# A change to a kernel

A Trainium2 kernel in raw Bass. Each change is traced through the code before it is run; then its result is given, and at the end why.

## The kernel

This version passes the check below. Parts that the changes do not touch are left out, as marked.

~~~python
from contextlib import ExitStack
import numpy as np
import concourse.bass as bass
from concourse import mybir
F32 = mybir.dt.float32
F16 = mybir.dt.float16
I32 = mybir.dt.int32
ALU = mybir.AluOpType
ACT = mybir.ActivationFunctionType
AX = mybir.AxisListType
P = 128
B, N, D = 32, 256, 128
TT = N // P
TILES = B * TT
LN_EPS = 1e-5
QH, KH, DH = 16, 8, 64
G2 = QH // KH
HPG = 4
GROUPS = QH // HPG
QW, KW = QH * DH, KH * DH
# ... lines 21 to 24 left out
NG, EG = 4, 4
# ... lines 26 to 30 left out
BANK = 512
# ... lines 32 to 41 left out
        def sb(name, shape, dt=F32):
            return ctx.enter_context(nc.sbuf_tensor(name, shape, dt))
# ... lines 44 to 46 left out
        self.rs = sb("rs", [P, TILES])
# ... lines 48 to 53 left out
        self.id32 = sb("id32", [P, P])
        self.id16 = sb("id16", [P, P], F16)
RSQRT_MAGIC = float(0x5F3759DF)
def ln_scales(dve, c, s_ln, at, tiles):
    rs, var, tmp, half = (x[:, tiles] for x in (c.rs, c.var, c.tmp, c.half))
# ... lines 59 to 91 left out
        last = dve.tensor_copy(c.mv[:, n * tiles:(n + 1) * tiles, :], c.agg[:, 0:tiles, :])
    last.then_inc(s_st, 1)
def setup(nc, c, ins, loads):
    with ExitStack() as ctx:
        def sb(name, shape, dt=F32):
            return ctx.enter_context(nc.sbuf_tensor(name, shape, dt))
# ... lines 98 to 113 left out
        def _(sp):
# ... lines 115 to 122 left out
        def _(gp):
# ... lines 124 to 130 left out
        def _(act):
# ... lines 132 to 135 left out
        def _(pe):
# ... lines 137 to 149 left out
        def _(dve):
            for l in range(2):
                dve.wait_ge(s_exp, l + 1)
                dve.tensor_scalar(sg[l][:, :], sg[l][:, :], 1.0, None, ALU.add).then_inc(s_sg, 1)
# ... lines 154 to 163 left out
            dve.tensor_scalar(out[:, :, :, 1, :], got[:, :, :, 1, :], 1.0, None, ALU.add)
# ... lines 165 to 172 left out
            dve.scalar_tensor_tensor(out[:, :, :, 2, :], sgn[:, :, :, :], -1.0, mag[:, :, :, :],
                                     ALU.add, ALU.mult).then_inc(s_gate, 1)
            dve.wait_ge(s_gate, 4)
ATTENTION0_LOADS = 6
def attention0_weights(nc, ctx):
    return Weights(nc, ctx, "a", wq=(D, QW), wkv=(D, 2 * KW), wo=(P, KW // P, D), nw=(D, 1), gam=(P, QW + KW),
                   gk=(P, KW))
def attention0_load(sp, w, ins):
    sp.dma_start(w["wq"][:, :], ins["L0_attn_Wq"]).then_inc(w.s_loaded, 16)
    sp.dma_start(w["wkv"][:, :], ins["L0_attn_Wkv"]).then_inc(w.s_loaded, 16)
    sp.dma_start(w["wo"][:, :, :], ins["L0_attn_Wout"].rearrange("(j p) n -> p j n", p=P)).then_inc(w.s_loaded, 16)
    sp.dma_start(w["nw"][:, :], ins["L0_attn_norm_w"].rearrange("(p a) -> p a", a=1)).then_inc(w.s_loaded, 16)
    sp.dma_start(w["gam"][:, 0:QW],
# ... lines 186 to 188 left out
def attention0(nc, c, weights):
    with ExitStack() as ctx:
        def sb(name, shape, dt=F32):
            return ctx.enter_context(nc.sbuf_tensor(name, shape, dt))
        def sem(name):
            return ctx.enter_context(nc.semaphore('a_' + name))
        wq, wkv, wo, nw, gam, gk = (weights[key] for key in ('wq', 'wkv', 'wo', 'nw', 'gam', 'gk'))
        QK = QW + KW
        VW = DH + 2
        heads = QH + KH
        MS = TT * heads
# ... lines 200 to 207 stand in the diff
        xn, hsq = sb('xn', [P, TT, D]), sb('hsq', [D, N])
        hT = [sb(f'hT{k}', [D, N]) for k in range(2)]
# ... lines 210 to 216 stand in the diff
        pr = [sb(f'pr{k}', [P, SC]) for k in range(2)]
        rl = [sb(f'rl{k}', [P, TT, G2]) for k in range(2)]
        on = [sb(f'on{k}', [P, TT, G2, DH]) for k in range(2)]
        as_ = sb('as', [P, TT, KW])
        at = sb('at', [P, KW // P, N])
        og = sb('og', [D, N])
        pS = ctx.enter_context(nc.psum_tensor('a_pS', [P, 3 * BANK], F32))
# ... lines 224 to 231 stand in the diff
        s_qk, s_sq, s_qg, s_ss, s_f, s_qn, s_hi, s_lo = (
            sem(x) for x in ('qk', 'sq', 'qg', 'ss', 'f', 'qn', 'hi', 'lo'))
        s_qt, s_qs, s_kt, s_ks = (sem(x) for x in ('qt', 'qs', 'kt', 'ks'))
        s_k2, s_v, s_va = (sem(x) for x in ('k2', 'v', 'va'))
        s_sc, s_th, s_pr, s_mk, s_pv, s_rl, s_on, s_as = (
            sem(x) for x in ('sc', 'th', 'pr', 'mk', 'pv', 'rl', 'on', 'as'))
        s_aT, s_at, s_o, s_og, s_oT, s_st = (sem(x) for x in ('aT', 'at', 'o', 'og', 'oT', 'st'))
        block = ctx.enter_context(nc.Block())
        @block.sync
        def _(sp):
            for n in range(B):
# ... lines 243 to 255 stand in the diff
        def pe_mean_square(pe, n):
            pe.wait_ge(s_hsq, n + 1)
            for t in range(TT):
# ... lines 259 to 298 stand in the diff
            w = wkv[:, 0:KW] if b == 2 else wq[:, b * BANK:(b + 1) * BANK]
# ... lines 300 to 344 stand in the diff
            if p == 0:
                pe.wait_ge(s_va, 2 * n + 2)
# ... lines 347 to 349 left out
            w, v = pr[g % 2], va[n % 2]
            for gg in range(G2):
                hh = p % 2 * G2 + gg
                for t in range(TT):
                    out = pO[p % 2][:, (t * G2 + gg) * VW:(t * G2 + gg + 1) * VW]
                    pe.matmul(out, w[:, hh * N + t * P:hh * N + (t + 1) * P], v[:, 0, p, :], start=True, stop=t == 0)
                last = pe.matmul(out, w[:, HPG * N + hh * P:HPG * N + (hh + 1) * P], v[:, 1, p, :], start=False, stop=True)
            last.then_inc(s_pv, 1)
# ... lines 358 to 390 stand in the diff
        def pe_out_back(pe, n):
            pe.wait_ge(s_og, n + 1)
            for t in range(TT):
                last = pe.transpose(pW[2][:, t * P:(t + 1) * P], og[:, t * P:(t + 1) * P], c.id32[:, :])
            last.then_inc(s_oT, 1)
        @block.tensor
        def _(pe):
            pe.wait_ge(s_prep, 5)
            for n in range(-3, B + 1):
                if 0 <= n < B:
# ... lines 401 to 459 stand in the diff
            if step == 0:
                dve.wait_ge(c.s_x[(n + 2) // SAMPLES_OF_LOAD], 16)
# ... lines 462 to 465 left out
            elif step == 1:
# ... lines 467 to 471 left out
            elif step == 2:
# ... lines 473 to 475 left out
                last = dve.tensor_scalar(ss[n % 2][:, LN:], ag[:, 0:TT, 1], LN_EPS, None, ALU.add)
# ... lines 477 to 480 left out
        def dve_normalise(dve, n):
            if n >= 2:
                dve.wait_ge(s_f, 9 * (n - 2) + 8)
                dve.wait_ge(s_ln, 4 * (n - 2) + 4)
            if n >= 1:
# ... lines 486 to 492 stand in the diff
            dve.wait_ge(s_ms, n + 1)
            if n >= 2:
                dve.wait_ge(s_f, 9 * n - 9)
            dve.tensor_scalar(ss[n % 2][:, MS:LN], pW[1][:, 0:TT], RMS_EPS, None, ALU.add).then_inc(s_msv, 1)
        def dve_gain(dve, n, m):
            t, b = m // 3, OF_BLOCK[m]
            if m == 0 and n == 0:
                dve.wait_ge(s_gam, 5)
            if n >= 2 and m == 0:
                dve.wait_ge(s_lo, 4 * n - 4)
            dve.wait_ge(s_sq, 6 * n + m + 1)
            cols = slice(b * BANK, (b + 1) * BANK)
            dve.tensor_tensor(qg[n % 2][:, t, cols], pW[BANK_OF[m]][:, :], gam[:, cols], ALU.mult).then_inc(s_qg, 1)
        def dve_sums(dve, n, t):
            dve.wait_ge(s_sq, 6 * n + 3 * (t + 1))
            if t == 0 and n >= 2:
                dve.wait_ge(s_f, 9 * n - 9)
# ... lines 510 to 525 stand in the diff
                dve.wait_ge(s_f, base + 2)
                dve.tensor_tensor(a, a, s, ALU.mult).then_inc(s_f, 1)
                dve.wait_ge(s_f, base + 3)
                dve.scalar_tensor_tensor(b, a, -10.0 / 3.0, a, ALU.add, ALU.mult).then_inc(s_f, 1)
            else:
                dve.wait_ge(s_f, base + 4)
                dve.scalar_tensor_tensor(r, b, 5.0, r, ALU.add, ALU.mult).then_inc(s_f, 1)
# ... lines 533 to 535 left out
                dve.scalar_tensor_tensor(b, a, -0.375 * 0.0703125, r, ALU.mult, ALU.mult).then_inc(s_f, 1)
# ... lines 537 to 549 stand in the diff
            dve.wait_ge(s_pv, 8 * n + p + 1)
            o = pO[p % 2][:, 0:TT * G2 * VW].rearrange('p (t g w) -> p t g w', t=TT, w=VW)
            dve.reciprocal(rl[p % 2][:, :, :], o[:, :, :, DH]).then_inc(s_rl, 1)
            dve.wait_ge(s_rl, 8 * n + p + 1)
# ... lines 554 to 566 stand in the diff
        def dve_measure(dve, n, step):
            measure(dve, c, s_st, n, TT, step)
        @block.vector
        def _(dve):
            first = slice(0, 2 * TT)
# ... lines 572 to 580 left out
            dve.tensor_copy(c.mv[:, first, :], ag[:, :, :]).then_inc(s_in, 1)
# ... lines 582 to 647 stand in the diff
            dve.wait_ge(s_st, 4 * B)
            ln_scales(dve, c, s_in, 3 + LN_STEPS, slice(0, TILES))
        def act_modulate(act, n):
            act.wait_ge(s_xT, n + 1)
            if n >= 2:
                act.wait_ge(s_v, 2 * n - 2)
            act.activation(hT[n % 2][:, :], pW[1][:, 0:N], ACT.Identity, scale=c.mod[:, 0, 1, n:n + 1], bias=c.mod[:, 0, 0, n:n + 1]).then_inc(s_hT, 1)
            act.wait_ge(s_hT, n + 1)
            if n >= 1:
                act.wait_ge(s_ms, n)
            act.activation(hsq[:, :], hT[n % 2][:, :], ACT.Square).then_inc(s_hsq, 1)
        def act_square_qk(act, n, m):
            t, b = m // 3, OF_BLOCK[m]
            act.wait_ge(s_qk, 6 * n + m + 1)
# ... lines 662 to 681 stand in the diff
                act.wait_ge(s_oT, n)
            act.activation(og[:, :], pW[2][:, 0:N], ACT.Copy, scale=c.mod[:, 0, 2, n:n + 1]).then_inc(s_og, 1)
        def act_softmax(act, n, g):
            act.wait_ge(s_sc, 4 * n + g + 1)
            if n or g:
                act.wait_ge(s_pr, 4 * n + g)
            act.activation(th[:, :], pS[:, :], ACT.Tanh, scale=1.0 / SOFTCLAMP).then_inc(s_th, 1)
            act.wait_ge(s_th, 4 * n + g + 1)
            if n or g >= 2:
                act.wait_ge(s_pv, 8 * n + 2 * g - 2)
            act.activation(pr[g % 2][:, :], th[:, :], ACT.Exp, scale=SOFTCLAMP * DH ** (-0.5)).then_inc(s_pr, 1)
        def act_take_heads(act, n, t):
# ... lines 694 to 754 stand in the diff
            for part in (p[:, 0:HPG * N].rearrange('p (h i) -> p h i', i=N)[:, :, 0:P], p[:, HPG * N:].rearrange('p (h i) -> p h i', i=P)):
                last = gp.affine_select(out=part, in_=part, compare_op=ALU.is_ge, fill=0.0, base=0, pattern=[[0, HPG], [1, P]], channel_multiplier=-1)
            last.then_inc(s_mk, 1)
        def gp_sum(gp, n, p):
# ... lines 759 to 762 left out
            gp.tensor_tensor(as_[:, :, p * DH:(p + 1) * DH], o[:, :, 0, :], o[:, :, 1, :], ALU.add).then_inc(s_as, 1)
        @block.gpsimd
        def _(gp):
            gp.memset(ones[:, :], 1.0 / D).then_inc(s_prep, 1)
            for v in va:
                gp.memset(v[:, :, :, DH:VW], 1.0).then_inc(s_prep, 1)
            gp.wait_ge(weights.s_loaded, 16 * ATTENTION0_LOADS)
            gp.tensor_scalar(gam[:, 0:QW], gam[:, 0:QW], 1.0, float(DH) ** 0.5, ALU.add, ALU.mult).then_inc(s_gam, 1)
            gp.tensor_scalar(gk[:, :], gk[:, :], 1.0, None, ALU.add).then_inc(s_gam, 1)
            gp.memset(gam[:, QW:], float(DH) ** 0.5).then_inc(s_gam, 1)
            gp.wait_ge(s_gam, 3)
# ... lines 774 to 780 stand in the diff
                    gp_sum(gp, n - 1, 6)
                    gp_sum(gp, n - 1, 7)
# ... lines 783 to 805 stand in the diff
    return Weights(nc, ctx, "b", un=(P, RT + ST, D), dn=(D, (RT + ST) * P), gn=(E, D), bias=(P, E))
# ... lines 807 to 816 left out
def moe(nc, c, weights, ahead):
    with ExitStack() as ctx:
        def sb(name, shape, dt=F32):
            return ctx.enter_context(nc.sbuf_tensor('b_' + name, shape, dt))
# ... lines 821 to 826 left out
        IT = RT + ST
# ... lines 828 to 832 left out
        sel = sb('sel', [P, RT, P], F16)
        lt4 = sb('lt4', [P, NG, NG])
        xn = sb('xn', [P, T4, D])
        hT = [sb(f'hT{k}', [D, W]) for k in range(2)]
# ... lines 837 to 844 left out
        cwp = sb('cwp', [P, T4, P], F16)
        cwT = [sb(f'cwT{k}', [P, W], F16) for k in range(2)]
        r, q, a = ([sb(f'{x}{k}', [P, W]) for k in range(4)] for x in ('r', 'q', 'a'))
        og = sb('og', [D, W])
        pX, pR, pD, pB = (ctx.enter_context(nc.psum_tensor('b_p' + x, [P, BANK], F32)) for x in 'XRDB')
        pU = [ctx.enter_context(nc.psum_tensor(f'b_pU{k}', [P, BANK], F32)) for k in range(2)]
        pC = [ctx.enter_context(nc.psum_tensor(f'b_pC{k}', [P, BANK], F32)) for k in range(2)]
        s_k, s_km, s_turned, s_taken, s_ln = (sem(x) for x in ('k', 'km', 'turned', 'taken', 'ln'))
        s_xn, s_xT, s_hT, s_lg, s_ex, s_rt, s_cT, s_cw = (
            sem(x) for x in ('xn', 'xT', 'hT', 'lg', 'ex', 'rt', 'cT', 'cw'))
        s_up, s_r, s_sq, s_cb, s_a, s_dn = (sem(x) for x in ('up', 'r', 'sq', 'cb', 'a', 'dn'))
        s_og, s_oT, s_st = (sem(x) for x in ('og', 'oT', 'st'))
# ... lines 857 to 864 left out
        def _(sp):
# ... lines 866 to 919 left out
        def _(pe):
            pe.wait_ge(weights.s_loaded, 16 * MOE_LOADS)
            for m, (_, blocks) in enumerate(turns):
                if m >= len(turn_banks):
                    pe.wait_ge(s_taken, m - len(turn_banks) + 1)
                at = 0
# ... lines 926 to 969 left out
        def dve_normalise(dve, n):
            if n >= 1:
                dve.wait_ge(s_xT, n)
            for t in range(T4):
                last = normalise(dve, c, xn[:, t, :], n * T4 + t)
            last.then_inc(s_xn, 1)
# ... lines 976 to 997 left out
        def dve_group_ranks(dve, n):
# ... lines 999 to 1011 left out
            every = [x[:, :, :].rearrange('p t (g e) -> p (t g) e', e=EG) for x in (mk, sc)]
# ... lines 1013 to 1049 left out
        def dve_add(dve, n):
            dve.wait_ge(s_oT, n + 1)
            add_to_x(dve, c, s_st, n, T4, pB[:, :])
# ... lines 1053 to 1055 left out
        def _(dve):
# ... lines 1057 to 1099 left out
        def act_modulate(act, n):
            if n >= 2:
                act.wait_ge(s_up, IT * (n - 1))
            act.wait_ge(s_xT, n + 1)
            for m in range(S2):
                last = act.activation(hT[n % 2][:, m * N:(m + 1) * N], pX[:, m * N:(m + 1) * N], ACT.Identity, scale=c.mod[:, 0, 4, n * S2 + m:n * S2 + m + 1], bias=c.mod[:, 0, 3, n * S2 + m:n * S2 + m + 1])
            last.then_inc(s_hT, 1)
# ... lines 1107 to 1114 left out
        def act_square(act, n, u):
            act.wait_ge(s_r, IT * n + u + 1)
            j = u - ST
            if u < ST:
                to = a[(IT * n + u) % 4]
                if n >= 1:
                    act.wait_ge(s_dn, IT * n + u - 3)
            else:
                to = q[j % 4]
# ... lines 1124 to 1139 left out
        def _(act):
# ... lines 1141 to 1168 left out
        def _(gp):
# ... lines 1170 to 1193 left out
def attention1_weights(nc, ctx):
    HD = H1 * DC
    return Weights(nc, ctx, "c", dq=(D, LAT), dkv=(D, LAT), up=(LAT, 3 * HD + H1 * DR), kr=(D, DR), wo=(HD, D),
                   tab=(P, 2 * N))
def attention1_load(sp, w, ins):
    HD = H1 * DC
# ... lines 1200 to 1208 left out
def attention1(nc, c, weights, ahead):
    with ExitStack() as ctx:
        def sb(name, shape, dt=F32):
            return ctx.enter_context(nc.sbuf_tensor('c_' + name, shape, dt))
        def sem(name):
            return ctx.enter_context(nc.semaphore('c_' + name))
        HD = H1 * DC
        VW = 32
# ... lines 1217 to 1222 left out
        xn, hT = sb('xn', [P, TT, D]), sb('hT', [D, N])
        qk = sb('qk', [P, groups, 2 * N])
        va = [sb(f'va{k}', [P, TT, H1, VW]) for k in range(3)]
# ... lines 1226 to 1228 left out
        an, at, og = sb('an', [P, TT, H1, DC]), sb('at', [HD, N]), sb('og', [D, N])
        pS = ctx.enter_context(nc.psum_tensor('c_pS', [P, HPG, BANK], F32))
        pA, pB, pC, pD = (ctx.enter_context(nc.psum_tensor('c_p' + x, [P, BANK], F32)) for x in 'ABCD')
        s_turned, s_taken, s_wm, s_ws, s_wr, s_z, s_ln = (
            sem(x) for x in ('turned', 'taken', 'wm', 'ws', 'wr', 'z', 'ln'))
        s_xn, s_xT, s_hT, s_qk, s_ev, s_v, s_va = (sem(x) for x in ('xn', 'xT', 'hT', 'qk', 'ev', 'v', 'va'))
        s_sc, s_ex, s_cl, s_mk, s_pv, s_vu = (sem(x) for x in ('sc', 'ex', 'cl', 'mk', 'pv', 'vu'))
        s_aT, s_rl, s_nm, s_bT, s_at, s_o, s_og, s_oT, s_st = (
# ... lines 1237 to 1257 left out
        def pe_values(pe, n):
            if n >= 1:
                pe.wait_ge(s_ev, 4 * n)
            for t in range(TT):
                last = pe.matmul(pB[:, t * HD:(t + 1) * HD], hT[:, t * P:(t + 1) * P], wv[:, :], start=True, stop=True)
            last.then_inc(s_v, 1)
# ... lines 1264 to 1274 left out
        def pe_weighted_values(pe, n, half):
# ... lines 1276 to 1288 left out
        def pe_heads_back(pe, n, t):
            if t == 0:
                pe.wait_ge(s_vu, 2 * n + 2)
                if n >= 1:
                    pe.wait_ge(s_st, 4 * n - 3)
            else:
                pe.wait_ge(s_nm, 2 * n + 1)
            for g in range(groups):
                last = pe.transpose(pD[:, g * P:(g + 1) * P], vu[n % 2][:, g, t * P:(t + 1) * P], c.id32[:, :])
            last.then_inc(s_aT, 1)
# ... lines 1299 to 1312 left out
        def _(pe):
# ... lines 1314 to 1371 left out
        def dve_normalise(dve, n, t):
            dve.wait_ge(s_aT, 2 * n + t + 1)
            heads = pD[:, :].rearrange('p (h w) -> p h w', w=VW)
            if n >= 1:
                dve.wait_ge(s_nm, 2 * n)
            dve.reciprocal(rl[:, t, :], heads[:, :, DC]).then_inc(s_rl, 1)
            dve.wait_ge(s_rl, 2 * n + t + 1)
            if n >= 1:
                dve.wait_ge(s_bT, n)
            dve.tensor_tensor(an[:, t, :, :], heads[:, :, 0:DC], rl[:, t, :].unsqueeze(2).broadcast_to((P, H1, DC)), ALU.mult).then_inc(s_nm, 1)
        def dve_add(dve, n):
            dve.wait_ge(s_oT, n + 1)
            add_to_x(dve, c, s_st, n, TT, pD[:, 0:N])
# ... lines 1385 to 1387 left out
        def _(dve):
# ... lines 1389 to 1435 left out
        def act_modulate(act, n):
            act.wait_ge(s_xT, n + 1)
            if n >= 1:
                act.wait_ge(s_qk, 4 * n)
            act.activation(hT[:, :], pA[:, 0:N], ACT.Identity, scale=c.mod[:, 1, 1, n:n + 1], bias=c.mod[:, 1, 0, n:n + 1]).then_inc(s_hT, 1)
# ... lines 1441 to 1450 left out
        def act_take_heads(act, n):
            act.wait_ge(s_bT, n + 1)
            if n >= 1:
                act.wait_ge(s_o, n)
            act.activation(at[:, :], pD[:, 0:N], ACT.Copy).then_inc(s_at, 1)
# ... lines 1456 to 1506 left out
def mlp_weights(nc, ctx):
# ... lines 1508 to 1510 left out
    for key in ("w1", "w2", "h1", "h2", "w3"):
        w.tensors[key + "16"] = ctx.enter_context(nc.sbuf_tensor(f"d_{key}16", list(w[key].shape), F16))
# ... lines 1513 to 1525 left out
def mlp(nc, c, weights, s_halved, out):
    with ExitStack() as ctx:
        def sb(name, shape, dt=F32):
            return ctx.enter_context(nc.sbuf_tensor('d_' + name, shape, dt))
# ... lines 1530 to 1551 left out
        pA, pB, pD, pX = (ctx.enter_context(nc.psum_tensor('d_p' + x, [P, BANK], F32)) for x in 'ABDX')
# ... lines 1553 to 1558 left out
        s_xn, s_xT, s_hf, s_hh, s_hx = (sem(x) for x in ('xn', 'xT', 'hf', 'hh', 'hx'))
        s_in, s_th, s_gf, s_uf, s_uh, s_a1 = (sem(x) for x in ('in', 'th', 'gf', 'uf', 'uh', 'a1'))
        s_m2, s_g2, s_h2, s_a2, s_m3, s_g3, s_h3, s_a3 = (sem(x) for x in ('m2', 'g2', 'h2', 'a2', 'm3', 'g3', 'h3', 'a3'))
        s_o, s_og, s_oT, s_st, s_out = (sem(x) for x in ('o', 'og', 'oT', 'st', 'out'))
# ... lines 1563 to 1689 left out
        def dve_add(dve, n):
            dve.wait_ge(s_oT, n + 1)
            xt = c.x[:, n * T4:(n + 1) * T4, :]
            dve.tensor_tensor(xt, xt, pX[:, :].rearrange('p (t d) -> p t d', t=T4), ALU.add).then_inc(s_st, 1)
# ... lines 1694 to 1744 left out
        def act_modulate(act, n):
            if n >= 1:
                act.wait_ge(s_hh, n)
            if n >= 1:
                act.wait_ge(s_hx, n)
            act.wait_ge(s_xT, n + 1)
            for m in range(S2):
                last = act.activation(hf[:, m * N:(m + 1) * N], pX[:, m * N:(m + 1) * N], ACT.Identity, scale=c.mod[:, 1, 4, n * S2 + m:n * S2 + m + 1], bias=c.mod[:, 1, 3, n * S2 + m:n * S2 + m + 1])
            last.then_inc(s_hf, 1)
# ... lines 1754 to 1765 left out
        def act_hi(act, n, j):
            act.wait_ge(s_uf, 4 * n + j + 1)
            if j == 0:
                if n >= 1:
                    act.wait_ge(s_m2, 4 * n)
            act.activation(a1[:, j, 0, :], uf[j % 2][:, :], ACT.Copy).then_inc(s_uh, 1)
# ... lines 1772 to 1848 left out
~~~

## The check

Each version is built for the chip and then run in the instruction-level simulator with its race detector on. The run must end, and the outputs must be finite and agree with the reference within bounds. A version can fail by a data race, a semaphore race, a deadlock, NaN or inf, wrong values, a read of memory that it has not written, or a refusal by the build. The simulator fills memory that was never written with NaN and refuses most reads of bytes that still belong to an earlier tile.

## Change 1, to the kernel above

~~~diff
--- before.py
+++ after.py
@@ -200,8 +200,10 @@
         LN = MS + TT
         SC = HPG * (N + P)
         PAIRS = KH
-        qp, kp = sb('qp', [P, TT, QH, 2 * DH], F16), sb('kp', [P, TT, KH, 2 * DH], F16)
-        qs = [sb(f'qs{k}', [P, QH, N], F16) for k in range(2)]
+        S4, SQ = P // 32, QH * 32
+        qp, kp = sb('qp', [P, TT, S4, SQ], F16), sb('kp', [P, TT, KH, 2 * DH], F16)
+        qt = sb('qt', [P, TT, S4, SQ], F16)
+        qs = [sb(f'qs{k}', [P, TT * S4, SQ], F16) for k in range(2)]
         k1 = [sb(f'k1{k}', [P, KH, N], F16) for k in range(2)]
         k2 = [sb(f'k2{k}', [P, KH, N], F16) for k in range(2)]
         ones = sb('ones', [P, 1])
@@ -210,7 +212,8 @@
         sq = sb('sq', [P, QK])
         qg = [sb(f'qg{k}', [P, TT, QK]) for k in range(2)]
         ss = [sb(f'ss{k}', [P, LN + TT]) for k in range(2)]
-        rr, t1, t2 = (sb(x, [P, LN + TT]) for x in ('rr', 'rt1', 'rt2'))
+        rr = [sb(f'rr{k}', [P, LN + TT]) for k in range(2)]
+        t1, t2 = (sb(x, [P, LN + TT]) for x in ('rt1', 'rt2'))
         st, ag = sb('st', [P, 2 * TT, 6]), sb('ag', [P, 2 * TT, 2])
         va = [sb(f'va{k}', [P, TT, KH, VW]) for k in range(2)]
         th = sb('th', [P, SC])
@@ -224,8 +227,7 @@
         pO = [ctx.enter_context(nc.psum_tensor(f'a_pO{k}', [P, BANK], F32)) for k in range(2)]
         pW = [ctx.enter_context(nc.psum_tensor(f'a_pW{k}', [P, BANK], F32)) for k in range(3)]
         OF_BLOCK = (0, 1, 2, 0, 1, 2)
-        BANK_OF = (0, 1, 2, 1, 0, 2)
-        QT_BANK = (1, 0, 0, 2)
+        BANK_OF = (0, 1, 0, 1, 2, 0)
         SAMPLES_OF_LOAD = B // X_LOADS
         s_prep, s_gam, s_in, s_ln = (sem(x) for x in ('prep', 'gam', 'in', 'ln'))
         s_xn, s_xT, s_hT, s_hsq, s_ms, s_msv = (sem(x) for x in ('xn', 'xT', 'hT', 'hsq', 'ms', 'msv'))
@@ -243,13 +245,19 @@
                 k = n % 2
                 if n >= 2:
                     sp.wait_ge(s_sc, 4 * (n - 1))
+                sp.wait_ge(s_qt, 2 * n + 2)
+                for j in range(S4):
+                    for g in range(S4):
+                        sp.dma_start(qs[k][32 * g:32 * (g + 1), j::S4, :], qt[32 * j:32 * (j + 1), :, g, :]).then_inc(s_qs, 16)
                 sp.wait_ge(s_ks, 2 * n + 2)
                 sp.dma_start(k2[k][0:DH, :, :], k1[k][DH:P, :, :]).then_inc(s_k2, 16)
                 sp.dma_start(k2[k][DH:P, :, :], k1[k][0:DH, :, :]).then_inc(s_k2, 16)
         def pe_transpose_x(pe, n):
             pe.wait_ge(s_xn, n + 1)
-            if n >= 1:
-                pe.wait_ge(s_qg, 6 * n - 2)
+            if n >= 2:
+                pe.wait_ge(s_va, 2 * n - 2)
+            elif n:
+                pe.wait_ge(s_qg, 4)
             for t in range(TT):
                 last = pe.transpose(pW[1][:, t * P:(t + 1) * P], xn[:, t, :], c.id32[:, :])
             last.then_inc(s_xT, 1)
@@ -259,40 +267,35 @@
                 last = pe.matmul(pW[1][:, t:t + 1], hsq[:, t * P:(t + 1) * P], ones[:, :], start=True, stop=True)
             last.then_inc(s_ms, 1)
         def pe_values(pe, n, t):
-            if t == 0:
-                if n >= 1:
-                    pe.wait_ge(s_qs, 4 * n)
-                else:
-                    pe.wait_ge(s_qg, 6)
+            if t:
+                pe.wait_ge(s_ks, 2 * n + 1)
             elif n + 1 < B:
-                pe.wait_ge(s_qg, 6 * n + 7)
+                pe.wait_ge(s_qg, 6 * n + 12)
             else:
-                pe.wait_ge(s_qs, 4 * n - 1)
-            pe.matmul(pW[(2, 0)[t]][:, :], hT[n % 2][:, t * P:(t + 1) * P], wkv[:, KW:2 * KW], start=True, stop=True).then_inc(s_v, 1)
+                pe.wait_ge(s_at, 2 * n - 4)
+            pe.matmul(pW[t][:, :], hT[n % 2][:, t * P:(t + 1) * P], wkv[:, KW:2 * KW], start=True, stop=True).then_inc(s_v, 1)
         def pe_project_qk(pe, n, m):
             if m == 0:
                 pe.wait_ge(s_hT, n + 1)
-                if n >= 2:
-                    pe.wait_ge(s_qs, 4 * n - 5)
+                if n >= 4:
+                    pe.wait_ge(s_at, 2 * n - 6)
+                elif n >= 2:
+                    pe.wait_ge(s_va, 2 * n - 3)
                 elif n:
-                    pe.wait_ge(s_qg, 5)
+                    pe.wait_ge(s_qg, 6)
             elif m == 1:
                 pe.wait_ge(s_msv, n + 1)
             elif m == 2:
-                if n:
-                    pe.wait_ge(s_va, 2 * n - 1)
+                pe.wait_ge(s_qg, 6 * n + 1)
             elif m == 3:
-                if n:
-                    pe.wait_ge(s_qs, 4 * n - 3)
-                else:
-                    pe.wait_ge(s_qg, 2)
+                pe.wait_ge(s_qg, 6 * n + 2)
             elif m == 4:
-                if n:
-                    pe.wait_ge(s_qs, 4 * n - 2)
-                else:
-                    pe.wait_ge(s_qg, 1)
-            elif n >= 3:
-                pe.wait_ge(s_st, 4 * n - 11)
+                if n >= 4:
+                    pe.wait_ge(s_st, 4 * n - 15)
+                elif n >= 2:
+                    pe.wait_ge(s_ks, 2 * n - 2)
+                elif n:
+                    pe.wait_ge(s_qg, 5)
             else:
                 pe.wait_ge(s_qg, 6 * n + 3)
             t, b = m // 3, OF_BLOCK[m]
@@ -300,45 +303,29 @@
             pe.matmul(pW[BANK_OF[m]][:, :], hT[n % 2][:, t * P:(t + 1) * P], w, start=True, stop=True).then_inc(s_qk, 1)
         def pe_turn_k(pe, n, t):
             pe.wait_ge(s_lo, 4 * n + t + 1)
-            if n >= 2:
-                pe.wait_ge(s_at, 2 * n - 3 + t)
-            elif t:
-                pe.wait_ge(s_va, 2 * n + 2)
+            if n + 1 < B:
+                pe.wait_ge(s_qg, 6 * n + 10 + t)
+            elif t == 0:
+                pe.wait_ge(s_va, 2 * n)
             else:
-                pe.wait_ge(s_qg, 6 * n + 8)
-            out = pW[1 - t][:, :].bitcast(F16)
+                pe.wait_ge(s_st, 4 * n - 11)
+            out = pW[1 + t][:, :].bitcast(F16)
             for p in range(KH):
                 last = pe.transpose(out[:, p * P:(p + 1) * P], kp[:, t, p, :], c.id16[:, :])
             last.then_inc(s_kt, 1)
-        def pe_turn_q(pe, n, i):
-            j, t = i // 2, i % 2
-            if j == 0:
-                pe.wait_ge(s_lo, 4 * n + 2 + t + 1)
-                pe.wait_ge(s_ks, 2 * n + t + 1)
-            elif n + 1 < B:
-                pe.wait_ge(s_qg, 6 * n + 11 + t)
-            elif t == 0:
-                pe.wait_ge(s_qs, 4 * n + 2)
-            else:
-                pe.wait_ge(s_st, 4 * n - 7)
-            out = pW[QT_BANK[i]][:, :].bitcast(F16)
-            for h in range(KH):
-                last = pe.transpose(out[:, h * P:(h + 1) * P], qp[:, t, j * KH + h, :], c.id16[:, :])
-            last.then_inc(s_qt, 1)
         def pe_scores(pe, n, g):
             k = n % 2
             if g == 0:
-                pe.wait_ge(s_qs, 4 * n + 2)
+                pe.wait_ge(s_qs, 256 * (n + 1))
                 pe.wait_ge(s_k2, 32 * (n + 1))
-            elif g == 2:
-                pe.wait_ge(s_qs, 4 * n + 4)
             if n or g:
                 pe.wait_ge(s_th, 4 * n + g)
             for hh in range(0, HPG, G2):
                 h = g * HPG + hh
                 for out, keys in ((pS[:, hh * N:(hh + G2) * N], 0), (pS[:, HPG * N + hh * P:HPG * N + (hh + G2) * P], 1)):
+                    moving = qs[k][:, keys * S4:, h * 32:(h + G2) * 32].rearrange('p j (h i) -> p h j i', h=G2)
                     for first, kk in ((True, k1[k]), (False, k2[k])):
-                        last = pe.matmul(out, kk[:, h // G2, keys * P:(keys + 1) * P], qs[k][:, h:h + G2, keys * P:N], start=first, stop=not first)
+                        last = pe.matmul(out, kk[:, h // G2, keys * P:(keys + 1) * P], moving, start=first, stop=not first)
             last.then_inc(s_sc, 1)
         def pe_weighted_values(pe, n, p):
             g = p // 2
@@ -358,33 +345,19 @@
         def pe_heads_back(pe, n, t):
             if t == 0:
                 pe.wait_ge(s_as, 8 * n + 8)
-                if n + 3 < B:
-                    pe.wait_ge(s_qg, 6 * n + 20)
-                elif n + 3 == B:
-                    pe.wait_ge(s_qg, 6 * B - 2)
-                elif n + 2 == B:
-                    pe.wait_ge(s_qs, 4 * B - 3)
+                if n + 2 < B:
+                    pe.wait_ge(s_ks, 2 * n + 6)
                 else:
-                    pe.wait_ge(s_at, 2 * n - 1)
+                    pe.wait_ge(s_st, 4 * n - 3)
             elif n + 2 < B:
-                pe.wait_ge(s_va, 2 * n + 6)
-            elif n + 2 == B:
-                pe.wait_ge(s_qs, 4 * B - 1)
+                pe.wait_ge(s_va, 2 * n + 5)
             else:
                 pe.wait_ge(s_at, 2 * n)
             for j in range(KW // P):
-                last = pe.transpose(pW[1 - t][:, j * P:(j + 1) * P], as_[:, t, j * P:(j + 1) * P], c.id32[:, :])
+                last = pe.transpose(pW[(2, 0)[t]][:, j * P:(j + 1) * P], as_[:, t, j * P:(j + 1) * P], c.id32[:, :])
             last.then_inc(s_aT, 1)
         def pe_out_project(pe, n):
             pe.wait_ge(s_at, 2 * n + 2)
-            if n + 3 < B:
-                pe.wait_ge(s_qg, 6 * n + 21)
-            elif n + 3 == B:
-                pe.wait_ge(s_va, 2 * B - 1)
-            elif n + 2 == B:
-                pe.wait_ge(s_qs, 4 * B)
-            else:
-                pe.wait_ge(s_st, 4 * n - 3)
             for j in range(KW // P):
                 last = pe.matmul(pW[2][:, 0:N], wo[:, j, :], at[:, j, :], start=j == 0, stop=j == KW // P - 1)
             last.then_inc(s_o, 1)
@@ -401,59 +374,46 @@
                     pe_scores(pe, n, 0)
                 if 0 <= n - 1 < B:
                     pe_weighted_values(pe, n - 1, 6)
+                    pe_weighted_values(pe, n - 1, 7)
                 if 0 <= n + 2 < B:
-                    pe_mean_square(pe, n + 2)
-                if 0 <= n < B:
-                    pe_turn_q(pe, n, 2)
-                if 0 <= n - 1 < B:
-                    pe_weighted_values(pe, n - 1, 7)
-                if 0 <= n < B:
-                    pe_turn_q(pe, n, 3)
-                if 0 <= n + 2 < B:
-                    pe_project_qk(pe, n + 2, 0)
-                    pe_project_qk(pe, n + 2, 1)
+                    for m in range(2, 6):
+                        pe_project_qk(pe, n + 2, m)
                 if 0 <= n < B:
                     pe_scores(pe, n, 1)
                     pe_weighted_values(pe, n, 0)
                 if 0 <= n + 1 < B:
-                    pe_values(pe, n + 1, 0)
+                    pe_turn_k(pe, n + 1, 0)
                 if 0 <= n < B:
                     pe_weighted_values(pe, n, 1)
                 if 0 <= n + 1 < B:
+                    pe_turn_k(pe, n + 1, 1)
+                    pe_values(pe, n + 1, 0)
                     pe_values(pe, n + 1, 1)
-                if 0 <= n - 1 < B:
-                    pe_heads_back(pe, n - 1, 0)
-                if 0 <= n + 2 < B:
-                    pe_project_qk(pe, n + 2, 2)
                 if 0 <= n < B:
                     pe_scores(pe, n, 2)
                     pe_weighted_values(pe, n, 2)
                 if 0 <= n - 1 < B:
+                    pe_heads_back(pe, n - 1, 0)
+                if 0 <= n < B:
+                    pe_weighted_values(pe, n, 3)
+                if 0 <= n - 1 < B:
                     pe_heads_back(pe, n - 1, 1)
-                if 0 <= n < B:
-                    pe_weighted_values(pe, n, 3)
+                if 0 <= n + 3 < B:
+                    pe_transpose_x(pe, n + 3)
                 if 0 <= n - 1 < B:
                     pe_out_project(pe, n - 1)
-                if 0 <= n + 1 < B:
-                    pe_turn_k(pe, n + 1, 0)
-                    pe_turn_k(pe, n + 1, 1)
                 if 0 <= n < B:
                     pe_scores(pe, n, 3)
                     pe_weighted_values(pe, n, 4)
-                if 0 <= n + 1 < B:
-                    pe_turn_q(pe, n + 1, 0)
+                if 0 <= n + 3 < B:
+                    pe_mean_square(pe, n + 3)
                 if 0 <= n < B:
                     pe_weighted_values(pe, n, 5)
-                if 0 <= n + 1 < B:
-                    pe_turn_q(pe, n + 1, 1)
                 if 0 <= n - 1 < B:
                     pe_out_back(pe, n - 1)
-                if 0 <= n + 2 < B:
-                    pe_project_qk(pe, n + 2, 3)
-                    pe_project_qk(pe, n + 2, 4)
-                    pe_project_qk(pe, n + 2, 5)
                 if 0 <= n + 3 < B:
-                    pe_transpose_x(pe, n + 3)
+                    pe_project_qk(pe, n + 3, 0)
+                    pe_project_qk(pe, n + 3, 1)
         def dve_ln(dve, n, step):
             if n + 2 >= B:
                 return
@@ -486,7 +446,7 @@
                 dve.wait_ge(s_xT, n)
             for t in range(TT):
                 tile = n * TT + t
-                scale = c.rs[:, tile:tile + 1] if n < 2 else rr[:, LN + t:LN + t + 1]
+                scale = c.rs[:, tile:tile + 1] if n < 2 else rr[n % 2][:, LN + t:LN + t + 1]
                 last = dve.tensor_scalar(xn[:, t, :], c.x[:, tile, :], c.mv[:, tile, 0:1], scale, ALU.subtract, ALU.mult)
             last.then_inc(s_xn, 1)
         def dve_mean_square(dve, n):
@@ -510,16 +470,15 @@
             dve.tensor_reduce(ss[n % 2][:, t * heads:(t + 1) * heads], sq[:, :].rearrange('p (h d) -> p h d', d=DH), AX.X, ALU.add).then_inc(s_ss, 1)
         def dve_factors(dve, n, part):
             base = 9 * n
-            s, r, a, b = (x[:, :] for x in (ss[n % 2], rr, t1, t2))
+            s, r, a, b = (x[:, :] for x in (ss[n % 2], rr[n % 2], t1, t2))
             if part == 0:
                 dve.wait_ge(s_ss, 2 * n + 2)
                 dve.wait_ge(s_msv, n + 1)
                 dve.wait_ge(s_ln, min(4 * n + 3, 4 * (B - 2)))
-                if n >= 1:
-                    dve.wait_ge(s_va, 2 * n)
-                    dve.wait_ge(s_qn, 2 * n)
-                if n >= 0:
-                    dve.wait_ge(s_xn, min(n + 2, B))
+                if n >= 2:
+                    dve.wait_ge(s_va, 2 * n - 2)
+                    dve.wait_ge(s_qn, 2 * n - 2)
+                dve.wait_ge(s_xn, min(n + 1, B))
                 dve.tensor_scalar(r.bitcast(I32), s.bitcast(I32), -0.5, RSQRT_MAGIC, ALU.mult, ALU.add).then_inc(s_f, 1)
                 dve.wait_ge(s_f, base + 1)
                 dve.tensor_tensor(a, r, r, ALU.mult).then_inc(s_f, 1)
@@ -537,13 +496,13 @@
                 dve.wait_ge(s_f, base + 7)
                 dve.scalar_tensor_tensor(r, b, 0.5625, r, ALU.add, ALU.mult).then_inc(s_f, 1)
                 dve.wait_ge(s_f, base + 8)
-                every = rr[:, 0:MS].rearrange('p (t h) -> p t h', t=TT)
-                rms = rr[:, MS:LN].unsqueeze(2).broadcast_to((P, TT, heads))
+                every = rr[n % 2][:, 0:MS].rearrange('p (t h) -> p t h', t=TT)
+                rms = rr[n % 2][:, MS:LN].unsqueeze(2).broadcast_to((P, TT, heads))
                 dve.scalar_tensor_tensor(every, rms, 1e12, every, ALU.mult, ALU.min).then_inc(s_f, 1)
         def dve_norm(dve, n, t):
             dve.wait_ge(s_f, 9 * n + 9)
             dve.wait_ge(s_qg, 6 * n + 3 * t + 3)
-            r = rr[:, t * heads:(t + 1) * heads].unsqueeze(2).broadcast_to((P, heads, DH))
+            r = rr[n % 2][:, t * heads:(t + 1) * heads].unsqueeze(2).broadcast_to((P, heads, DH))
             q = qg[n % 2][:, t, :].rearrange('p (h d) -> p h d', d=DH)
             dve.tensor_tensor(q, q, r, ALU.mult).then_inc(s_qn, 1)
         def dve_outputs(dve, n, p):
@@ -554,13 +513,11 @@
             if n or p >= 2:
                 dve.wait_ge(s_as, 8 * n + p - 1)
             dve.tensor_tensor(on[p % 2][:, :, :, :], o[:, :, :, 0:DH], rl[p % 2][:, :, :].unsqueeze(3).broadcast_to((P, TT, G2, DH)), ALU.mult).then_inc(s_on, 1)
-        def dve_take_q(dve, n, i):
-            j, t = i // 2, i % 2
-            dve.wait_ge(s_qt, 4 * n + i + 1)
-            if i == 0 and n >= 2:
-                dve.wait_ge(s_sc, 4 * n - 4)
-            out = qs[n % 2][:, j * KH:(j + 1) * KH, t * P:(t + 1) * P]
-            dve.tensor_copy(out, pW[QT_BANK[i]][:, :].bitcast(F16).rearrange('p (h i) -> p h i', i=P)).then_inc(s_qs, 1)
+        def dve_turn_q(dve, n, t):
+            dve.wait_ge(s_lo, 4 * n + 2 + t + 1)
+            if n >= 1 and t == 0:
+                dve.wait_ge(s_qs, 256 * n)
+            dve.transpose(qt[:, t, :, :].rearrange('p g r -> p (g r)'), qp[:, t, :, :].rearrange('p g r -> p (g r)')).then_inc(s_qt, 1)
         def dve_add(dve, n):
             dve.wait_ge(s_oT, n + 1)
             add_to_x(dve, c, s_st, n, TT, pW[2][:, 0:N])
@@ -582,66 +539,60 @@
             dve.wait_ge(s_in, 3)
             ln_scales(dve, c, s_in, 3, first)
             for n in range(-3, B + 1):
-                if 0 <= n + 1 < B:
-                    dve_gain(dve, n + 1, 5)
-                    dve_sums(dve, n + 1, 1)
+                if 0 <= n + 2 < B:
+                    dve_ln(dve, n + 2, 0)
                 if 0 <= n - 1 < B:
                     dve_outputs(dve, n - 1, 6)
                 if 0 <= n + 2 < B:
-                    dve_mean_square(dve, n + 2)
-                if 0 <= n < B:
-                    dve_take_q(dve, n, 2)
+                    dve_gain(dve, n + 2, 2)
+                    dve_ln(dve, n + 2, 1)
+                if 0 <= n - 1 < B:
+                    dve_outputs(dve, n - 1, 7)
+                if 0 <= n + 2 < B:
+                    dve_gain(dve, n + 2, 3)
+                    dve_sums(dve, n + 2, 0)
+                    dve_gain(dve, n + 2, 4)
+                    dve_ln(dve, n + 2, 2)
+                    dve_gain(dve, n + 2, 5)
+                    dve_ln(dve, n + 2, 3)
                 if 0 <= n + 1 < B:
-                    dve_factors(dve, n + 1, 0)
-                if 0 <= n - 1 < B:
-                    dve_outputs(dve, n - 1, 7)
-                if 0 <= n < B:
-                    dve_take_q(dve, n, 3)
+                    dve_turn_q(dve, n + 1, 0)
+                if 0 <= n < B:
+                    dve_outputs(dve, n, 0)
+                if 0 <= n + 2 < B:
+                    dve_sums(dve, n + 2, 1)
                 if 0 <= n + 1 < B:
-                    dve_factors(dve, n + 1, 1)
+                    dve_turn_q(dve, n + 1, 1)
                 if 0 <= n + 2 < B:
-                    dve_gain(dve, n + 2, 0)
-                if 0 <= n + 1 < B:
-                    dve_norm(dve, n + 1, 0)
-                if 0 <= n + 2 < B:
-                    dve_gain(dve, n + 2, 1)
-                if 0 <= n < B:
-                    dve_outputs(dve, n, 0)
-                if 0 <= n + 1 < B:
-                    dve_norm(dve, n + 1, 1)
+                    dve_factors(dve, n + 2, 0)
                 if 0 <= n < B:
                     dve_outputs(dve, n, 1)
                 if 0 <= n + 2 < B:
-                    dve_ln(dve, n + 2, 0)
-                    dve_gain(dve, n + 2, 2)
-                    dve_ln(dve, n + 2, 1)
-                    dve_sums(dve, n + 2, 0)
+                    dve_factors(dve, n + 2, 1)
+                if 0 <= n + 3 < B:
+                    dve_normalise(dve, n + 3)
                 if 0 <= n < B:
                     dve_outputs(dve, n, 2)
                 if 0 <= n + 2 < B:
-                    dve_ln(dve, n + 2, 2)
+                    dve_norm(dve, n + 2, 0)
                 if 0 <= n < B:
                     dve_outputs(dve, n, 3)
                 if 0 <= n + 2 < B:
-                    dve_ln(dve, n + 2, 3)
+                    dve_norm(dve, n + 2, 1)
                 if 0 <= n < B:
                     dve_outputs(dve, n, 4)
-                if 0 <= n + 1 < B:
-                    dve_take_q(dve, n + 1, 0)
+                if 0 <= n + 3 < B:
+                    dve_mean_square(dve, n + 3)
                 if 0 <= n < B:
                     dve_outputs(dve, n, 5)
-                if 0 <= n + 1 < B:
-                    dve_take_q(dve, n + 1, 1)
+                if 0 <= n - 1 < B:
+                    dve_add(dve, n - 1)
                 if 0 <= n + 3 < B:
-                    dve_normalise(dve, n + 3)
-                if 0 <= n - 1 < B:
-                    dve_add(dve, n - 1)
-                if 0 <= n + 2 < B:
-                    dve_gain(dve, n + 2, 3)
+                    dve_gain(dve, n + 3, 0)
                 if 0 <= n - 1 < B:
                     dve_measure(dve, n - 1, 1)
-                if 0 <= n + 2 < B:
-                    dve_gain(dve, n + 2, 4)
+                if 0 <= n + 3 < B:
+                    dve_gain(dve, n + 3, 1)
                 if 0 <= n - 1 < B:
                     dve_measure(dve, n - 1, 2)
                     dve_measure(dve, n - 1, 3)
@@ -662,20 +613,22 @@
             if b == 0 and (n or t):
                 act.wait_ge(s_ss, 2 * n + t)
             act.activation(sq[:, b * BANK:(b + 1) * BANK], pW[BANK_OF[m]][:, :], ACT.Square).then_inc(s_sq, 1)
+        def halves(n, u, t):
+            if u:
+                return tuple(qp[:, t, g:g + S4 // 2, :].rearrange('p g (h i) -> p h g i', i=32) for g in (0, S4 // 2)) + (
+                    qg[n % 2][:, t, 0:QW].rearrange('p (h g i) -> p h g i', g=S4 // 2, i=32),)
+            return kp[:, t, :, 0:DH], kp[:, t, :, DH:], qg[n % 2][:, t, QW:].rearrange('p (h d) -> p h d', d=DH)
         def act_hi(act, n, u, t):
             act.wait_ge(s_qn, 2 * n + t + 1)
             if n >= 1:
-                if u:
-                    act.wait_ge(s_qt, 4 * n - 1 + t)
-                else:
-                    act.wait_ge(s_kt, 2 * n - 1 + t)
-            to, x = ((kp, qg[n % 2][:, t, QW:]), (qp, qg[n % 2][:, t, 0:QW]))[u]
-            act.activation(to[:, t, :, 0:DH], x.rearrange('p (h d) -> p h d', d=DH), ACT.Copy).then_inc(s_hi, 1)
+                act.wait_ge((s_kt, s_qt)[u], 2 * n - 1 + t)
+            hi, _, x = halves(n, u, t)
+            act.activation(hi, x, ACT.Copy).then_inc(s_hi, 1)
         def act_take_k(act, n, t):
             act.wait_ge(s_kt, 2 * n + t + 1)
             if t == 0 and n >= 2:
                 act.wait_ge(s_sc, 4 * n - 4)
-            act.activation(k1[n % 2][:, :, t * P:(t + 1) * P], pW[1 - t][:, :].bitcast(F16).rearrange('p (h i) -> p h i', i=P), ACT.Copy).then_inc(s_ks, 1)
+            act.activation(k1[n % 2][:, :, t * P:(t + 1) * P], pW[1 + t][:, :].bitcast(F16).rearrange('p (h i) -> p h i', i=P), ACT.Copy).then_inc(s_ks, 1)
         def act_gate(act, n):
             act.wait_ge(s_o, n + 1)
             if n >= 1:
@@ -694,61 +647,56 @@
             if t == 0 and n >= 1:
                 act.wait_ge(s_o, n)
             act.wait_ge(s_aT, 2 * n + t + 1)
-            act.activation(at[:, :, t * P:(t + 1) * P], pW[1 - t][:, :].rearrange('p (j i) -> p j i', i=P), ACT.Copy).then_inc(s_at, 1)
+            act.activation(at[:, :, t * P:(t + 1) * P], pW[(2, 0)[t]][:, :].rearrange('p (j i) -> p j i', i=P), ACT.Copy).then_inc(s_at, 1)
         def act_take_values(act, n, t):
             if t == 0:
                 if n >= 2:
                     act.wait_ge(s_pv, 8 * n - 8)
                 act.wait_ge(s_f, 9 * n + 8)
             act.wait_ge(s_v, 2 * n + t + 1)
-            act.activation(va[n % 2][:, t, :, 0:DH], pW[(2, 0)[t]][:, :].rearrange('p (h d) -> p h d', d=DH), ACT.Copy, scale=rr[:, MS + t:MS + t + 1]).then_inc(s_va, 1)
+            act.activation(va[n % 2][:, t, :, 0:DH], pW[t][:, :].rearrange('p (h d) -> p h d', d=DH), ACT.Copy, scale=rr[n % 2][:, MS + t:MS + t + 1]).then_inc(s_va, 1)
         @block.scalar
         def _(act):
             act.wait_ge(weights.s_loaded, 16 * ATTENTION0_LOADS)
             for w in (wq, wkv):
                 act.activation(w[:, :], w[:, :], ACT.Copy, scale=nw[:, 0:1]).then_inc(s_prep, 1)
             for n in range(-3, B + 1):
-                if 0 <= n + 2 < B:
-                    act_modulate(act, n + 2)
                 if 0 <= n < B:
                     act_softmax(act, n, 0)
                 if 0 <= n + 2 < B:
-                    act_square_qk(act, n + 2, 0)
-                    act_square_qk(act, n + 2, 1)
+                    for m in range(2, 6):
+                        act_square_qk(act, n + 2, m)
                 if 0 <= n < B:
                     act_softmax(act, n, 1)
                 if 0 <= n + 1 < B:
+                    act_take_k(act, n + 1, 0)
+                    act_take_k(act, n + 1, 1)
                     act_take_values(act, n + 1, 0)
-                    act_hi(act, n + 1, 0, 0)
                     act_take_values(act, n + 1, 1)
+                if 0 <= n < B:
+                    act_softmax(act, n, 2)
                 if 0 <= n - 1 < B:
                     act_take_heads(act, n - 1, 0)
-                if 0 <= n + 1 < B:
-                    act_hi(act, n + 1, 0, 1)
+                    act_take_heads(act, n - 1, 1)
+                if 0 <= n + 3 < B:
+                    act_modulate(act, n + 3)
                 if 0 <= n + 2 < B:
-                    act_square_qk(act, n + 2, 2)
-                if 0 <= n + 1 < B:
-                    act_hi(act, n + 1, 1, 0)
-                if 0 <= n < B:
-                    act_softmax(act, n, 2)
-                if 0 <= n - 1 < B:
-                    act_take_heads(act, n - 1, 1)
-                if 0 <= n + 1 < B:
-                    act_take_k(act, n + 1, 0)
-                    act_hi(act, n + 1, 1, 1)
-                    act_take_k(act, n + 1, 1)
+                    act_hi(act, n + 2, 0, 0)
+                    act_hi(act, n + 2, 0, 1)
                 if 0 <= n - 1 < B:
                     act_gate(act, n - 1)
                 if 0 <= n < B:
                     act_softmax(act, n, 3)
                 if 0 <= n + 2 < B:
-                    act_square_qk(act, n + 2, 3)
-                    act_square_qk(act, n + 2, 4)
-                    act_square_qk(act, n + 2, 5)
+                    act_hi(act, n + 2, 1, 0)
+                    act_hi(act, n + 2, 1, 1)
+                if 0 <= n + 3 < B:
+                    act_square_qk(act, n + 3, 0)
+                    act_square_qk(act, n + 3, 1)
         def gp_lo(gp, n, u, t):
             gp.wait_ge(s_hi, 4 * n + 2 * u + t + 1)
-            to, x = ((kp, qg[n % 2][:, t, QW:]), (qp, qg[n % 2][:, t, 0:QW]))[u]
-            gp.tensor_tensor(to[:, t, :, DH:2 * DH], x.rearrange('p (h d) -> p h d', d=DH), to[:, t, :, 0:DH], ALU.subtract).then_inc(s_lo, 1)
+            hi, lo, x = halves(n, u, t)
+            gp.tensor_tensor(lo, x, hi, ALU.subtract).then_inc(s_lo, 1)
         def gp_mask(gp, n, g):
             gp.wait_ge(s_pr, 4 * n + g + 1)
             p = pr[g % 2]
@@ -774,7 +722,7 @@
             gq = gam[:, 0:QW].rearrange('p (h g d) -> p h g d', g=G2, d=DH)
             for g in range(G2):
                 gp.tensor_tensor(gq[:, :, g, :], gq[:, :, g, :], gk[:, :].rearrange('p (h d) -> p h d', d=DH), ALU.mult).then_inc(s_gam, 1)
-            for n in range(-1, B + 1):
+            for n in range(-2, B + 1):
                 if 0 <= n < B:
                     gp_mask(gp, n, 0)
                 if 0 <= n - 1 < B:
@@ -783,23 +731,24 @@
                 if 0 <= n < B:
                     gp_mask(gp, n, 1)
                     gp_sum(gp, n, 0)
-                if 0 <= n + 1 < B:
-                    gp_lo(gp, n + 1, 0, 0)
-                if 0 <= n < B:
                     gp_sum(gp, n, 1)
-                if 0 <= n + 1 < B:
-                    gp_lo(gp, n + 1, 0, 1)
-                    gp_lo(gp, n + 1, 1, 0)
-                if 0 <= n < B:
                     gp_mask(gp, n, 2)
                     gp_sum(gp, n, 2)
+                if 0 <= n + 2 < B:
+                    gp_lo(gp, n + 2, 0, 0)
+                if 0 <= n < B:
                     gp_sum(gp, n, 3)
-                if 0 <= n + 1 < B:
-                    gp_lo(gp, n + 1, 1, 1)
+                if 0 <= n + 2 < B:
+                    gp_lo(gp, n + 2, 0, 1)
                 if 0 <= n < B:
                     gp_mask(gp, n, 3)
+                if 0 <= n + 2 < B:
+                    gp_lo(gp, n + 2, 1, 0)
+                if 0 <= n < B:
                     gp_sum(gp, n, 4)
                     gp_sum(gp, n, 5)
+                if 0 <= n + 2 < B:
+                    gp_lo(gp, n + 2, 1, 1)
 MOE_LOADS = 6
 def moe_weights(nc, ctx):
     RT, ST = E * EI // P, SI // P
~~~

### Trace

1. The hunks, in order.
   - Buffers: `qp` becomes `[P, TT, S4, SQ]` with S4 = 4 and SQ = 512, `qt` is new, and `qs` is `[P, 8, 512]`.
   - `rr` becomes a pair.
   - `BANK_OF` becomes (0,1,0,1,2,0), and `QT_BANK` goes.
   - SP: 16 DMAs per sample carry `qt` into `qs`, with `s_qs` += 16 each.
   - PE: waits on `pW` banks are rewritten in transpose_x, values, project_qk, turn_k, heads_back and out_project. `pe_turn_q` is removed, and scores read a strided `moving`.
   - PE loop: reordered, so that m = 2..5 run one iteration after m = 0, 1.
   - DVE: `rr[n % 2]`, weaker waits in `dve_factors`, `dve_turn_q` replacing `dve_take_q`, and the loop reordered.
   - ACT: `halves`, `act_hi`, the banks of take_k, take_heads and take_values, and the loop reordered.
   - GpSimd: `gp_lo` through `halves`, with the loop starting at -2 and running a sample further ahead.

2. Does the block transpose give the layout that the scores need? The Trainium skill's VectorE page says the DVE transpose works in independent 32×32 blocks, SBUF to SBUF. `qp[32j+b, t, g, 32h+i]` therefore becomes `qt[32j+i, t, g, 32h+b]`. The DMA takes `qt[32 * j:32 * (j + 1), :, g, :]`, shape [32,2,512], into `qs[k][32 * g:32 * (g + 1), j::S4, :]`, indices j and j+4, also [32,2,512]. So `qs[32g+i, 4t+j, 32h+b]` holds dim 32g+i, with g = 0, 1 high and g = 2, 3 low. `moving` as `p h j i` orders tokens as 128t+32j+b, 512 columns for keys 0 and 256 for keys 1. The values land correctly.

3. Can `s_qs` or `qt` be raced? The 16 DMAs add 256 per sample. `dve_turn_q(n, 0)` waits `s_qs` at 256 * n before overwriting `qt`, and SP waits `s_qt` at 2n+2 before issuing sample n. DMAs of two samples are therefore never in flight together. `qs[k]` is reused after `s_sc` reaches 4(n-1), which covers samples through n-2. Nothing is left open here.

4. `qp` and `kp` reuse: `act_hi` waits `(s_kt, s_qt)[u]` at 2n-1+t, which is exactly the turn of sample n-1, tile t. `halves` pairs [P,16,2,32] with [P,16,2,32] for u = 1. GpSimd touches SBUF only. Closed.

5. Bank 0 on PE in iteration n: m2(n+2), m5(n+2), values(n+1,0), heads_back(n-1,1), m0(n+3).
   - m2 waits `s_qg` 6s+1 (m0 evacuated), and m5 waits 6s+3.
   - values waits 6s+12, i.e. gain 5 of sample s+1.
   - heads_back waits `s_va` 2s+5.
   - m0 waits `s_at` 2s-6, or `s_va` 2s-3 for s = 2, 3, or `s_qg` 6 for s = 1.
   - At the tail, values(B-1,0) waits `s_at` 2B-6, which is heads_back(B-4,1) taken. These counts match.

6. Bank 1: m3, turn_k(n+1,0), values(n+1,1), transpose_x(n+3), mean_square(n+3), m1(n+3). The waits are `s_qg` 6s+2; 6s+10; `s_ks` 2s+1; `s_va` 2s-2 (or `s_qg` 4 for s = 1); `s_hsq`; `s_msv`. Each names the last reader of the previous content.

7. Bank 2: m4, turn_k(n+1,1), heads_back(n-1,0), out_project, out_back.
   - m4 waits `s_st` 4s-15 = 4(s-4)+1, with `s_ks` 2s-2 for s = 2, 3 and `s_qg` 5 for s = 1.
   - turn_k waits `s_qg` 6s+11.
   - heads_back waits `s_ks` 2s+6, or `s_st` 4s-3 at the tail.
   - The wait removed from `pe_out_project` is covered: heads_back(n,0) now owns the same bank, and `s_at` 2n+2 shows it has been taken.
   - The bank plan is orderly.

8. Do the reordered queues still make progress? `sq` is one buffer `[P, QK]`, shared by both tiles of a sample. `act_square_qk` guards it with `if b == 0 and (n or t): act.wait_ge(s_ss, 2 * n + t)`. For m = 3, `OF_BLOCK[3]` is 0 and t = 1, so ACT waits `s_ss` >= 2n+1, which is the increment of `dve_sums(n, 0)`.

9. Where does DVE now issue that sum? The new loop reads `dve_gain(dve, n + 2, 3)` and then `dve_sums(dve, n + 2, 0)`. The gain waits `dve.wait_ge(s_sq, 6 * n + m + 1)`, for m = 3 the value 6n+4, which is the square of m = 3. The old loop had the sum of tile 0 after gain 2 and before gain 3.

10. By hand for sample 0. In loop trip -3, m0 and m1 are squared and gained, so `s_sq` = 2 and `s_qg` = 2.
    - In trip -2, ACT squares m2 (b = 2, no `s_ss` wait), so `s_sq` = 3. DVE does gain(0,2), so `s_qg` = 3.
    - ACT goes on to m3 and waits `s_ss` >= 1, with `s_ss` = 0.
    - DVE goes on to gain(0,3) and waits `s_sq` >= 4, with `s_sq` = 3.
    - `dve_sums(0, 0)` stands behind that gain in the DVE queue, and the square of m3 stands behind the ACT wait.

11. Can something else raise either semaphore, or can DVE pass its blocked gain? `s_ss` is raised in the printed lines only by `dve_sums`, and `s_sq` only by `act_square_qk`. The PSUM page of the Trainium skill calls the ScalarE and VectorE queues strict FIFO. A later sum cannot overtake the gain, so the cycle is closed. Every sample has it, because t = 1 makes the condition true even at n = 0.

12. PE at that moment can issue m3 (`s_qg` >= 2), m4 and m5 (`s_qg` >= 3). It then stops in transpose_x(1) on `s_qg` >= 4. Nothing in PE, SP or GpSimd feeds `s_ss`.

13. Remaining places, briefly.
    - `rr[n % 2]` reuse waits `s_va` 2n-2 and `s_qn` 2n-2, covering sample n-2. `dve_normalise(n+1)` reads the pair's entry of parity n+1, written by factors(n-1), and factors(n+1) waits `s_xn` n+2.
    - SBUF grows by 8192 B for `qt` and 208 B for the second `rr`. The full total needs unprinted shapes, so it cannot be formed.

14. Weighing. The layout, banks and DMA counts hold in the printed lines. The ACT/DVE cycle over `s_ss` and `s_sq` at m = 3 of sample 0 is certain on every schedule and comes before any output. A refusal of the new transpose or lack of space is only a possibility with no line behind it. The forecast is a hang in trip -2.

Verdict before the run: it deadlocks (chance of passing: 3 in 100).

### Result

The version deadlocked.

~~~text
DeadlockException: Deadlock detected!
simulate(): machine quiescent with 28 timeline(s) still parked — deadlock:
  core 0 I-10121: parked on SemWait { wait: SyncWait { sync_type: semaphore, id: 135, ant_name: Some("a_ss"), wait_mode: sem_ge_imm, wait_value: Some(1), wait_reg: None }, receive_overhead_ns: 8 }
  core 0 I-12505: parked on SemWait { wait: SyncWait { sync_type: semaphore, id: 138, ant_name: Some("a_hi"), wait_mode: sem_ge_imm, wait_value: Some(1), wait_reg: None }, receive_overhead_ns: 35 }
[cut]
~~~

## Trying a fix

Steps 10 and 11 found it. The wait on `a_ss` for 1 is the ACT wait before square 3 of sample 0; `a_hi` for 1 is GpSimd's first `gp_lo`, starved downstream. The remaining timelines are cut. The tile 0 sum must precede gain 3.

~~~diff
--- before.py
+++ after.py
@@ -550,6 +550,6 @@
                     dve_outputs(dve, n - 1, 7)
                 if 0 <= n + 2 < B:
+                    dve_sums(dve, n + 2, 0)
                     dve_gain(dve, n + 2, 3)
-                    dve_sums(dve, n + 2, 0)
                     dve_gain(dve, n + 2, 4)
                     dve_ln(dve, n + 2, 2)
~~~

The sum needs only `s_sq` at 6n+3, which squares 0 to 2 supply, so it raises `s_ss` to 2n+1 and frees square 3 and gain 3. The tile 1 sum already precedes the next sample's square 0. The printed bank, `rr`, `qt` and `qs` waits recount cleanly. The first hang hid everything later, so a race through a left-out wait or an operand problem in the strided `moving` remains the main risk, smaller than the chance of passing. Chance of passing: 82 in 100.

The patched version passed the check.

The pass confirms that the ACT/DVE cycle is gone and that no second fault shows; the patched version was not run on a chip. The swap cures the fault without a new wait. "The sum needs only `s_sq` at 6n+3" leaves out the wait that `dve_sums` has for t = 0 and n >= 2, `s_f` at 9n-9; `dve_factors(n - 2, 1)` raises it two trips earlier, so it does not block the sum. It gives up gain 3 ahead of the sum on DVE. "The tile 0 sum must precede gain 3" holds only with the single buffer `sq = sb('sq', [P, QK])`. The printed loops show no other place to mend.

## Why change 1 failed

An in-order queue cannot pass a blocked wait, so an increment queued behind that wait cannot release it. The rule comes from the code's semaphore counts and the strict FIFO that the Trainium skill's PSUM page gives for ScalarE and VectorE. Before the change the DVE loop issued `dve_sums(dve, n + 2, 0)` after gain 2 and before gain 3 of the same trip. A chip would hang on the same waits (not run).

The trace in hindsight. The forecast was right, and steps 8 to 11 decided it. Step 12 is false in a detail: `pe_transpose_x(1)` first waits `s_xn` >= 2, and `dve_normalise(1)` stands behind the blocked gain in the DVE queue, so PE stops there and not on `s_qg` >= 4; m4 of sample 0 has no `s_qg` wait either. Step 6 is loose on `s_hsq`: that count comes from the square of `hT`, which only follows the activation that reads the bank. Neither touches the cycle.

Recounted: `qt` takes 2·4·512·2 = 8192 B, and the second `rr` takes (48+2+2)·4 = 208 B.

The pass of the patched version settles for the simulator the doubts of steps 2 to 7, 13 and 14: layout, `s_qs` counts, banks, space and the legality of the transpose. Step 13 said that its space total needs unprinted shapes; step 5's tail check is partial, quoting the last sample only.

To carry over. When instructions are reordered on in-order engine queues, check for each wait that the instruction raising its semaphore does not now stand behind a wait that needs, directly or through other engines, the waiter or something queued behind it.
